# A change to a kernel

A Trainium2 kernel in Tile for eight cores. Each change is traced through the code before it is run; then its result is given, and at the end why.

## The inputs

From the reference program:

~~~python
kernel_name = 'mk_conv_seq_d1_conv_nhwc512_a6ee92'
_drawn_inputs = setup_float32
def setup_float32(seed: int = 0):
    np.random.seed(seed)
    _w = jnp.asarray
    def _rec_inputs():
        import jax
        import jax.numpy as jnp
        _gk = jax.random.key(0)
        x = 7.22e-05 + 1 * jax.random.normal(jax.random.fold_in(_gk, 1), (16, 32, 32, 512), jnp.float32)
        return x
    x = _rec_inputs()
    def _L0_conv_setup():
        import jax, jax.numpy as jnp
        import numpy as np
        N_HEADS = 8
        D_HEAD = 64
        SCALE = D_HEAD ** (-0.5)
        key = jax.random.key(0)
        k1, k2, k3 = jax.random.split(key, 3)
        B, H, W, C = (16, 32, 32, 512)
        ft = jax.random.normal(k1, (B, H, W, C), dtype=jnp.float32)
        w_qkv = jax.random.normal(k2, (C, N_HEADS * D_HEAD * 3), dtype=jnp.float32) * C ** (-0.5)
        b_qkv = jnp.zeros((N_HEADS * D_HEAD * 3,), dtype=jnp.float32)
        w_out = jax.random.normal(k3, (N_HEADS * D_HEAD, C), dtype=jnp.float32) * (N_HEADS * D_HEAD) ** (-0.5)
        b_out = jnp.zeros((C,), dtype=jnp.float32)
        return {'ft': ft, 'w_qkv': w_qkv, 'b_qkv': b_qkv, 'w_out': w_out, 'b_out': b_out}
    _L0_conv_all = _L0_conv_setup()
    _L0_conv_in = {k: v for k, v in _L0_conv_all.items() if k in ('w_qkv', 'b_qkv', 'w_out', 'b_out', )}
    del _L0_conv_all
    return {
        "x": x,
        "L0_conv_w_qkv": _L0_conv_in["w_qkv"],
        "L0_conv_b_qkv": _L0_conv_in["b_qkv"],
        "L0_conv_w_out": _L0_conv_in["w_out"],
        "L0_conv_b_out": _L0_conv_in["b_out"],
    }
def setup_float32(seed=0):
    import zlib
    import numpy as np
    out = dict(_drawn_inputs(seed))
    spreads = {'L0_conv_b_qkv': (0.0, 0.1), 'L0_conv_b_out': (0.0, 0.1)}
    factors = {}
    for name, (base, spread) in spreads.items():
        noise = np.random.default_rng([zlib.crc32(name.encode()), seed]).standard_normal(out[name].shape)
        drawn = base * np.exp(spread * noise) if base else spread * noise
        out[name] = jnp.asarray(drawn.astype(out[name].dtype))
    for name, factor in factors.items():
        out[name] = (out[name] * factor).astype(out[name].dtype)
    return out
def setup_inputs():
    return {k: jnp.asarray(v).astype(jnp.bfloat16) for k, v in setup_float32(0).items()}
~~~

## The kernel

This version passes the check below.

~~~python
from concourse import mybir
from concourse.libnrt import PhysicalAddress, get_dma_mask_from_physical, logical_to_physical_core_id
from concourse.masks import make_identity
BF = mybir.dt.bfloat16
F32 = mybir.dt.float32
ALU = mybir.AluOpType
ACTF = mybir.ActivationFunctionType
ET = mybir.EngineType
NB = 2
NH = 8
NP = 4
D = 64
SCALE = D ** -0.5
RMIN, RMAX = 1e-30, 1e25
def input_shard_spec():
    return {"x": (("core_a", "core_b", "hbm"), None, None, None)}
def kernel(tc, ins, outs):
    nc = tc.nc
    x = ins["x"]
    wqkv, bqkv = ins["L0_conv_w_qkv"], ins["L0_conv_b_qkv"]
    wout, bout = ins["L0_conv_w_out"], ins["L0_conv_b_out"]
    out = outs[0]
    xv = x[:, :, :, :].rearrange("b h w c -> (b h w) c").rearrange("(t p) c -> p t c", p=128)
    ov = out[:, :, :, :].rearrange("b h w c -> (b h w) c").rearrange("(r t p) c -> r t p c", r=8, p=128)
    stages = [(2 * s, 2) for s in range(7)] + [(14, 1), (15, 1)]
    stage_of = {t0 + n - 1: s for s, (t0, n) in enumerate(stages)}
    wv = wqkv[:, :].rearrange("(cc p) n -> p cc n", p=128)
    wov = wout[:, :].rearrange("(cc p) n -> p cc n", p=128)
    HALF = (slice(0, 64), slice(64, 128))
    land2 = nc.dram_tensor("reland", [7, 16, 128, 512], BF)
    land = [nc.dram_tensor(f"land{s}", [7, n, 128, 512], BF) for s, (t0, n) in enumerate(stages)]
    with tc.sbuf_pool(name="const", bufs=1) as cst, tc.sbuf_pool(name="work", bufs=2) as wk, \
            tc.psum_pool(name="psum", bufs=2) as ps, \
            tc.collective(replica_groups=[list(range(8))],
                          shared_outs=[t[:, :, :, :] for t in land] + [land2[:, :, :, :], (flags := cst.tile([128, 8, 16], BF, name="flags"))[:]],
                          sems=len(stages) + 2) as coll:
        mm = nc.tensor.matmul
        xs = [[cst.tile([128, 4, 512], BF, name=f"x{b}{h}") for h in range(2)] for b in range(NB)]
        w = [cst.tile([128, 4, 384], BF, name=f"w{p}") for p in range(NP)]
        wo = cst.tile([128, 4, 512], BF, name="wo")
        brow4 = cst.tile([4, 384], BF, name="brow4")
        brow = cst.tile([4, 2, 128], BF, name="brow")
        bvrow = cst.tile([1, 8, 64], BF, name="bvrow")
        borow = cst.tile([1, 512], BF, name="borow")
        ident = cst.tile([128, 128], BF, name="ident")
        make_identity(nc, ident[:])
        def loadw(eng, p):
            eng.dma_start(out=w[p][:], in_=wv[:, :, 384 * p:384 * p + 384])
        for t2 in range(2):
            nc.sync.dma_start(out=xs[0][0][:, 2 * t2:2 * t2 + 2, :], in_=xv[:, 2 * t2:2 * t2 + 2, :])
        loadw(nc.scalar, 0)
        nc.scalar.dma_start(out=brow4[:], in_=bqkv[:].rearrange("(p n) -> p n", p=NP))
        nc.scalar.dma_start(out=bvrow[:], in_=bqkv[:].rearrange("(o h t d) -> t o h d", o=1, h=8, t=3)[2])
        nc.scalar.dma_start(out=borow[:], in_=bout[:].rearrange("(o n) -> o n", o=1))
        nc.sync.dma_start(out=xs[0][1][:], in_=xv[:, 4:8, :])
        for p in range(1, NP):
            loadw(nc.sync, p)
        for h in range(2):
            nc.sync.dma_start(out=xs[1][h][:], in_=xv[:, 8 + 4 * h:12 + 4 * h, :])
        nc.sync.dma_start(out=wo[:], in_=wov)
        warm = cst.tile([128, 640], BF, name="warm")
        nc.vector.memset(warm[:], 0.0)
        ones = cst.tile([1, 128], BF, name="ones")
        nc.vector.memset(ones[:], 1.0)
        bias = cst.tile([128, 2, 4], F32, name="bias")
        bvb = cst.tile([128, 512], F32, name="bvb")
        bob = cst.tile([128, 512], F32, name="bob")
        wqk = [cst.tile([128, 4, 2, 128], BF, name=f"wqk{p}") for p in range(NP)]
        xT = [[cst.tile([128, 4, 512], BF, name=f"xT{b}{h}", tag=f"xT{h}") for h in range(2)] for b in range(NB)]
        QT = [[[cst.tile([128, 512], BF, name=f"q{b}{p}{h}") for h in range(2)] for p in range(NP)] for b in range(NB)]
        KT = [[[cst.tile([128, 512], BF, name=f"k{b}{p}{h}") for h in range(2)] for p in range(NP)] for b in range(NB)]
        V = [[[cst.tile([128, 4, 2, D + 1], BF, name=f"v{b}{p}{h}") for h in range(2)] for p in range(NP)] for b in range(NB)]
        R = [[cst.tile([128, 2, 512], BF, name=f"r{b}{q}") for q in range(4)] for b in range(NB)]
        xb = [[cst.tile([128, 512], F32, name=f"xb{b}{t}") for t in range(8)] for b in range(NB)]
        rc = cst.tile([128, 36, 4], F32, name="rc")
        nc.vector.memset(rc[:], 1.0)
        onecol = cst.tile([128, 1], BF, name="onecol")
        nc.vector.memset(onecol[:], 1.0)
        for b in range(NB):
            for p in range(NP):
                for h in range(2):
                    nc.gpsimd.memset(V[b][p][h][:, :, :, D:D + 1], 1.0)
        def acc():
            return ps.tile([128, 512], F32, name="f", tag="f")
        def accb():
            return ps.tile([128, 1024], BF, name="fb", tag="f")
        def f_xT(b, h, t2, eng=None):
            a = accb()
            d = a[:].rearrange("p (c n) -> p c n", c=4)
            for t in range(2):
                for cc in range(4):
                    nc.tensor.transpose(d[:, cc, t * 128:t * 128 + 128], xs[b][h][:, 2 * t2 + t, cc * 128:cc * 128 + 128], ident[:])
            dst = xT[b][h][:, :, 256 * t2:256 * t2 + 256]
            if eng is nc.scalar:
                nc.scalar.copy(dst, d)
            else:
                nc.vector.tensor_copy(dst, d)
            yield
        def f_qk(b, p, kind, h, eng=None):
            a = acc()
            for cc in range(4):
                mm(a[:], lhsT=wqk[p][:, cc, kind, :], rhs=xT[b][h][:, cc, :], start=cc == 0, stop=cc == 3)
                if cc == 1:
                    yield
            dst = (QT, KT)[kind][b][p][h][:]
            if eng is nc.scalar:
                nc.scalar.activation(dst, a[:], ACTF.Identity, bias=bias[:, kind, p:p + 1])
            else:
                nc.vector.tensor_scalar_add(dst, a[:], bias[:, kind, p:p + 1])
            yield
        def f_v(b, p, h):
            a = acc()
            wsel = w[p][:].rearrange("p c (h t d) -> p c h t d", h=2, t=3)
            for t in range(4):
                for cc in range(4):
                    mm(a[:, t * 128:t * 128 + 128], lhsT=xT[b][h][:, cc, t * 128:t * 128 + 128], rhs=wsel[:, cc, :, 2, :],
                       start=t == 0 and cc == 0, stop=cc == 3, skip_group_check=True)
                if t == 1:
                    yield
            nc.vector.tensor_tensor(V[b][p][h][:, :, :, 0:D], a[:].rearrange("p (t h d) -> p t h d", t=4, h=2),
                                    bvb[:, 128 * p:128 * p + 128].rearrange("p (h d) -> p h d", h=2).unsqueeze(1).to_broadcast([128, 4, 2, D]), op=ALU.add)
            yield
        def run(gen):
            for _ in gen:
                pass
        RT = {}
        made = {}
        slot = [0]
        mine = {}
        def f_rT(b, t0, n):
            a = accb()
            d = a[:, 0:512 * n].rearrange("p (t c n) -> p t c n", t=n, c=4)
            for t in range(n):
                for hc in range(4):
                    nc.tensor.transpose(d[:, t, hc, :], R[b][(t0 + t) // 2][:, (t0 + t) % 2, hc * 128:hc * 128 + 128], ident[:])
            rt = wk.tile([128, n, 4, 128], BF, name="rt", tag="rt", bufs=3, padded_shape=[128, 2, 4, 128])
            nc.vector.tensor_copy(rt[:], d)
            for t in range(n):
                RT[b, t0 + t] = rt[:, t]
                made[b, t0 + t] = slot[0]
            yield
        def f_out(b, t, redo=None):
            s = next(i for i, (t0, n) in enumerate(stages) if t0 <= 8 * b + t < t0 + n)
            t0, n = stages[s]
            j = 8 * b + t - t0
            if j == 0 and redo is None:
                mine[s] = wk.tile([128, n, 512], BF, name="mine", tag="mine", bufs=9, padded_shape=[128, 2, 512])
            a = acc()
            for hc in range(4):
                mm(a[:], lhsT=RT[b, t][:, hc, :], rhs=wo[:, hc, :], start=hc == 0, stop=hc == 3)
                if hc == 1:
                    yield
            nc.vector.tensor_tensor(mine[s][:, j, :] if redo is None else redo, a[:], xb[b][t][:], op=ALU.add)
            if j == n - 1 and redo is None:
                send(s)
            yield
        def root_args(arm):
            root_phys = logical_to_physical_core_id(arm.logical - arm.logical % 8, arm.node_id_4)
            root = PhysicalAddress.from_phys(root_phys, node_id=arm.node_id_4)
            return dict(pid=root.pnc, routing_id=root.rid, dma_engine_mask=get_dma_mask_from_physical(arm.pa.phys, root_phys))
        def root_inc(arm):
            root_phys = logical_to_physical_core_id(arm.logical, arm.node_id_4)
            srcs = [logical_to_physical_core_id(arm.logical + r, arm.node_id_4) for r in range(1, 8)]
            return sum(bin(get_dma_mask_from_physical(src, root_phys)).count("1") for src in srcs)
        def send(s):
            t0, n = stages[s]
            for arm in tc.SwitchCoreId([ET.Pool, ET.SP], n=256):
                rank = arm.logical % 8
                if rank:
                    coll.remote_dma(land[s][rank - 1].rearrange("t p c -> p t c"), mine[s][:], remote_sem=coll.sems[s], **root_args(arm))
                else:
                    if s == 0:
                        coll.wait_entry_barrier(synchronizes=[t[:, :, :, :] for t in land])
                    nc.sync.dma_start(out=ov[0, t0:t0 + n].rearrange("t p c -> p t c"), in_=mine[s][:])
                    coll.wait_inc(coll.sems[s], root_inc(arm), acquire=[land[s][:, :, :, :]])
                    nc.sync.dma_start(out=ov[1:8, t0:t0 + n].rearrange("r t (a p) c -> r t a (p c)", p=16),
                                      in_=land[s][:, :, :, :].rearrange("r t (a p) c -> r t a (p c)", p=16))
        def guard_send():
            lim = cst.tile([128, 2], F32, name="lim")
            bad = cst.tile([128, 2], F32, name="bad")
            myflag = cst.tile([128, 16], BF, name="myflag")
            rcf = rc[:].rearrange("p a b -> p (a b)")
            nc.vector.tensor_reduce(lim[:, 0:1], rcf, axis=mybir.AxisListType.X, op=ALU.min)
            nc.vector.tensor_reduce(lim[:, 1:2], rcf, axis=mybir.AxisListType.X, op=ALU.max)
            nc.vector.tensor_single_scalar(bad[:, 0:1], lim[:, 0:1], RMIN, op=ALU.is_ge)
            nc.vector.tensor_single_scalar(bad[:, 1:2], lim[:, 1:2], RMAX, op=ALU.is_le)
            nc.vector.tensor_tensor(bad[:, 0:1], bad[:, 0:1], bad[:, 1:2], op=ALU.mult)
            nc.vector.tensor_scalar(out=myflag[:], in0=bad[:, 0:1].to_broadcast([128, 16]), scalar1=-1.0, scalar2=1.0, op0=ALU.mult, op1=ALU.add)
            coll.remote_dma_broadcast_einops(flags[:], myflag[:], remote_sem=coll.sems[len(stages)], repeat="R p f -> S p R f")
        def guard_recv():
            coll.wait_inc(coll.sems[len(stages)], 16, acquire=[flags[:]])
            anyf = cst.tile([128, 1], BF, name="anyf")
            nc.vector.tensor_reduce(anyf[:], flags[:].rearrange("p r f -> p (r f)"), axis=mybir.AxisListType.X, op=ALU.max)
            tot = ps.tile([1, 1], F32, name="tot", tag="av")
            mm(tot[:], lhsT=anyf[:], rhs=onecol[:], start=True, stop=True)
            toti = cst.tile([1, 1], mybir.dt.int32, name="toti")
            nc.vector.tensor_copy(toti[:], tot[:])
            return nc.values_load(toti[0:1, 0:1], min_val=0, max_val=128)
        def safe_path():
            for b in range(NB):
                for p in range(NP):
                    for h in range(2):
                        for t in range(8):
                            s = ps.tile([128, 1024], F32, name="s2", tag="s")
                            for kh in range(2):
                                mm(s[:, 512 * kh:512 * kh + 512], lhsT=QT[b][p][t // 4][HALF[h], t % 4 * 128:t % 4 * 128 + 128],
                                   rhs=KT[b][p][kh][HALF[h], :], start=True, stop=True)
                            mx = wk.tile([128, 2], F32, name="mx", tag="mx")
                            nc.vector.tensor_reduce(mx[:, 0:1], s[:], axis=mybir.AxisListType.X, op=ALU.max)
                            nc.vector.tensor_single_scalar(mx[:, 1:2], mx[:, 0:1], -SCALE, op=ALU.mult)
                            pq = wk.tile([128, 1024], BF, name="pq", tag="P", bufs=5)
                            nc.scalar.activation(pq[:], s[:], ACTF.Exp, scale=SCALE, bias=mx[:, 1:2])
                            a = accb()
                            for kt in range(8):
                                nc.tensor.transpose(a[:, kt * 128:kt * 128 + 128], pq[:, kt * 128:kt * 128 + 128], ident[:])
                            pt = wk.tile([128, 1024], BF, name="pt", tag="P", bufs=5)
                            nc.vector.tensor_copy(pt[:], a[:])
                            o = ps.tile([128, D + 1], F32, name="o2", tag="av")
                            for kt in range(8):
                                mm(o[:], lhsT=pt[:, kt * 128:kt * 128 + 128], rhs=V[b][p][kt // 4][:, kt % 4, h, :], start=kt == 0, stop=kt == 7)
                            r = wk.tile([128, 1], F32, name="r2", tag="r2")
                            nc.vector.reciprocal(r[:], o[:, D:D + 1])
                            c = (2 * p + h) * D
                            nc.vector.tensor_scalar_mul(R[b][t // 2][:, t % 2, c:c + D], o[:, 0:D], r[:])
                for t in range(0, 8, 2):
                    run(f_rT(b, t, 2))
                    for i in (t, t + 1):
                        run(f_out(b, i, xs[b][i // 4][:, i % 4, :]))
            for arm in tc.SwitchCoreId([ET.Pool, ET.SP], n=256):
                rank = arm.logical % 8
                sem = coll.sems[len(stages) + 1]
                for j in range(4):
                    src = xs[j // 2][j % 2]
                    if rank:
                        coll.remote_dma(land2[rank - 1, 4 * j:4 * j + 4].rearrange("t p c -> p t c"), src[:], remote_sem=sem, **root_args(arm))
                    else:
                        nc.sync.dma_start(out=ov[0, 4 * j:4 * j + 4].rearrange("t p c -> p t c"), in_=src[:])
                if rank == 0:
                    coll.wait_inc(sem, 4 * root_inc(arm), acquire=[land2[:, :, :, :]])
                    nc.sync.dma_start(out=ov[1:8], in_=land2[:, :, :, :])
        units = [(0, p, 2 * q, 2) for p in range(NP) for q in range(4)]
        units += [(1, p, 2 * q, 2) for p in range(NP) for q in range(2)]
        units += [(1, p, 4, 2) for p in range(NP)]
        units += [(1, p, t, 1) for t in (6, 7) for p in range(NP)]
        steps = [(u, j) for u in range(len(units)) for j in range(2 * units[u][3])]
        P = {}
        AV = {}
        ready = {}
        def qk(i):
            u, j = steps[i]
            b, p, t0, n = units[u]
            nk = 4 // n
            s = ps.tile([128, 2, nk, 128 * n], F32, name="s", tag="s")
            for k in range(nk):
                kt = nk * j + k
                for h in range(2):
                    mm(s[:, h, k, :], lhsT=KT[b][p][kt // 4][HALF[h], kt % 4 * 128:kt % 4 * 128 + 128],
                       rhs=QT[b][p][t0 // 4][HALF[h], t0 % 4 * 128:t0 % 4 * 128 + 128 * n], start=True, stop=True, skip_group_check=True)
            P[i] = wk.tile([128, 2, nk, 128 * n], BF, name="P", tag="P", bufs=5)
            nc.scalar.activation(P[i][:].rearrange("p a b c -> p (a b c)"), s[:].rearrange("p a b c -> p (a b c)"), ACTF.Exp, scale=SCALE)
        def av(i, g):
            u, j = steps[i]
            b, p, t0, n = units[u]
            nk = 4 // n
            if j == 0:
                AV[u] = ps.tile([128, n, 2, D + 1], F32, name="av", tag="av")
            a = AV[u]
            pt = P.pop(i)
            for k in range(nk):
                kt = nk * j + k
                for t in range(n):
                    for h in range(2):
                        mm(a[:, t, h, :], lhsT=pt[:, h, k, t * 128:t * 128 + 128], rhs=V[b][p][kt // 4][:, kt % 4, h, :],
                           start=kt == 0 and t == 0 and h == 0, stop=kt == 7, skip_group_check=True)
            if kt == 7:
                r = rc[:, u, 0:2 * n].rearrange("p (t h) -> p t h", t=n)
                nc.vector.reciprocal(r, a[:, :, :, D])
                nc.vector.tensor_tensor(R[b][t0 // 2][:, t0 % 2:t0 % 2 + n].rearrange("p t (h d) -> p t h d", h=8)[:, :, 2 * p:2 * p + 2, :], a[:, :, :, 0:D],
                                        r.unsqueeze(3).to_broadcast([128, n, 2, D]), op=ALU.mult)
                if p == 3:
                    ready[b, t0] = g
        fill = []
        credit = 0.0
        def add(dl, cost, fn, *a, rel=None):
            gen = fn(*a)
            for _ in range(2 if cost == 1 else 1):
                fill.append((dl, min(cost, .5), gen, rel, a[:2] if fn is f_out else None))
        def fillers(g, want):
            nonlocal credit
            slot[0] += 1
            while fill:
                dl, cost, gen, rel, src = fill[0]
                if not want(dl):
                    break
                if rel is not None and (rel not in ready or g <= ready[rel]):
                    credit = min(credit, .5)
                    break
                if src is not None and made[src] == slot[0]:
                    break
                fill.pop(0)
                next(gen)
                credit -= cost
        def pair(b, p, c0):
            add(c0 - 1, 1, f_qk, b, p, 0, 0)
            add(c0 - 1, 1, f_qk, b, p, 1, 0)
            add(c0, 1, f_qk, b, p, 1, 1)
            add(c0, 1, f_v, b, p, 0)
            add(c0 + 1, 1, f_v, b, p, 1)
        for c2 in range(2):
            add(0, .5, f_xT, 0, 1, c2)
        pair(0, 0, 0)
        del fill[2:6]
        add(3, 1, f_qk, 0, 0, 0, 1)
        for p in range(1, 4):
            pair(0, p, 8 * p)
            add(8 * p + 3, 1, f_qk, 0, p, 0, 1)
        for h in range(2):
            for c2 in range(2):
                add(29, .5, f_xT, 1, h, c2)
        for p in range(4):
            pair(1, p, 32 + 4 * p)
        for p in range(4):
            add(47 + 2 * p, 1, f_qk, 1, p, 0, 1)
        for b, t0, n, dl in [(0, 0, 2, 35), (0, 2, 2, 38), (0, 4, 2, 41), (0, 6, 2, 45), (1, 0, 2, 50), (1, 2, 2, 54), (1, 4, 2, 59), (1, 6, 1, 62), (1, 7, 1, 999)]:
            add(dl, .25 * n, f_rT, b, t0, n, rel=(b, t0))
            for t in range(n):
                add(dl, 1, f_out, b, t0 + t, rel=(b, t0))
        fill.sort(key=lambda f: f[0])
        with tc.manual_schedule(engines={ET.PE, ET.Activation, ET.DVE}):
            wm = ps.tile([128, 512], F32, name="wm", tag="av")
            for _ in range(6):
                mm(wm[:], lhsT=warm[:, 0:128], rhs=warm[:, 128:640], start=True, stop=True)
            run(f_xT(0, 0, 0))
            run(f_xT(0, 0, 1, nc.scalar))
            nc.vector.tensor_copy(wqk[0][:].rearrange("p c t (h d) -> p c t h d", h=2), w[0][:].rearrange("p c (h t d) -> p c t h d", h=2, t=3)[:, :, 0:2])
            q0, k0 = f_qk(0, 0, 0, 0), f_qk(0, 0, 1, 0, nc.scalar)
            next(q0)
            next(k0)
            nc.vector.tensor_copy(brow[:].rearrange("p t (h d) -> p t h d", h=2), brow4[:].rearrange("p (h t d) -> p t h d", h=2, t=3)[:, 0:2])
            bp = ps.tile([128, 2, 4], BF, name="bp", tag="av")
            for t in range(2):
                nc.tensor.transpose(bp[:, t, :], brow[:, t, :], ident[0:4, 0:4])
            nc.vector.tensor_copy(bias[:], bp[:])
            next(q0)
            next(k0)
            for row, dst in ((bvrow[:].rearrange("o h d -> o (h d)"), bvb), (borow[:], bob)):
                bb = ps.tile([128, 512], F32, name="bb", tag="av")
                mm(bb[:], lhsT=ones[:], rhs=row, start=True, stop=True)
                nc.vector.tensor_copy(dst[:], bb[:])
            for b in range(NB):
                for t in range(8):
                    nc.gpsimd.tensor_tensor(xb[b][t][:], xs[b][t // 4][:, t % 4, :], bob[:], op=ALU.add)
            NC = len(steps) // 2
            for g in range(NC + 1):
                for i in (2 * g, 2 * g + 1):
                    if g < NC:
                        qk(i)
                rate = tot = 0.0
                for dl, cost, *_r in fill:
                    tot += cost
                    if dl < 900:
                        rate = max(rate, tot / max(1, dl - g + 1))
                credit += rate
                fillers(g, lambda dl: dl <= g)
                for i in (2 * g - 2, 2 * g - 1):
                    if i >= 0:
                        av(i, g)
                if g < 3:
                    for p in (g + 1,):
                        nc.vector.tensor_copy(wqk[p][:].rearrange("p c t (h d) -> p c t h d", h=2), w[p][:].rearrange("p c (h t d) -> p c t h d", h=2, t=3)[:, :, 0:2])
                fillers(g, lambda dl: credit >= .5)
            guard_send()
            for dl, cost, gen, rel, src in fill:
                next(gen)
        with tc.If(guard_recv() > 0):
            safe_path()
~~~

## The check

Each version is built for the chip and then run in the instruction-level simulator with its race detector on. The run must end, and the outputs must be finite and agree with the reference within bounds. A version can fail by a data race, a semaphore race, a deadlock, NaN or inf, wrong values, a read of memory that it has not written, or a refusal by the build. The simulator fills memory that was never written with NaN and refuses most reads of bytes that still belong to an earlier tile. Tile gives a tile its slot at its first write; tiles of one tag take their slots in the order in which the code first writes them, while other ready work may be reordered; a deadlock over slots is found when the kernel is built.

## Change 1, to the kernel above

~~~diff
--- before.py
+++ after.py
@@ -280,32 +280,31 @@
                 if p == 3:
                     ready[b, t0] = g
         fill = []
-        credit = 0.0
-        def add(dl, cost, fn, *a, rel=None):
+        def add(dl, cost, fn, *a, rel=0):
             gen = fn(*a)
             for _ in range(2 if cost == 1 else 1):
-                fill.append((dl, min(cost, .5), gen, rel, a[:2] if fn is f_out else None))
-        def fillers(g, want):
-            nonlocal credit
-            slot[0] += 1
-            while fill:
-                dl, cost, gen, rel, src = fill[0]
-                if not want(dl):
-                    break
-                if rel is not None and (rel not in ready or g <= ready[rel]):
-                    credit = min(credit, .5)
-                    break
-                if src is not None and made[src] == slot[0]:
-                    break
-                fill.pop(0)
-                next(gen)
-                credit -= cost
+                fill.append((dl, min(cost, .5), gen, rel))
+        def place(ncyc, late):
+            level = .5
+            while True:
+                todo = list(fill)
+                plan = [[] for _ in range(ncyc)]
+                for g in reversed(range(ncyc)):
+                    room = level if g < late else .5
+                    while todo and todo[-1][0] >= g and (room >= todo[-1][1] - .01 or any(f[3] >= g for f in todo)):
+                        piece = todo.pop()
+                        room -= piece[1]
+                        plan[g].insert(0, piece)
+                if not todo:
+                    print(level, [len(x) for x in plan]); return plan
+                level += .125
         def pair(b, p, c0):
-            add(c0 - 1, 1, f_qk, b, p, 0, 0)
-            add(c0 - 1, 1, f_qk, b, p, 1, 0)
-            add(c0, 1, f_qk, b, p, 1, 1)
-            add(c0, 1, f_v, b, p, 0)
-            add(c0 + 1, 1, f_v, b, p, 1)
+            r = p if b == 0 else 20
+            add(c0 - 1, 1, f_qk, b, p, 0, 0, rel=r)
+            add(c0 - 1, 1, f_qk, b, p, 1, 0, rel=r)
+            add(c0, 1, f_qk, b, p, 1, 1, rel=r)
+            add(c0, 1, f_v, b, p, 0, rel=r)
+            add(c0 + 1, 1, f_v, b, p, 1, rel=r)
         for c2 in range(2):
             add(0, .5, f_xT, 0, 1, c2)
         pair(0, 0, 0)
@@ -313,7 +312,7 @@
         add(3, 1, f_qk, 0, 0, 0, 1)
         for p in range(1, 4):
             pair(0, p, 8 * p)
-            add(8 * p + 3, 1, f_qk, 0, p, 0, 1)
+            add(8 * p + 3, 1, f_qk, 0, p, 0, 1, rel=p)
         for h in range(2):
             for c2 in range(2):
                 add(29, .5, f_xT, 1, h, c2)
@@ -321,10 +320,11 @@
             pair(1, p, 32 + 4 * p)
         for p in range(4):
             add(47 + 2 * p, 1, f_qk, 1, p, 0, 1)
-        for b, t0, n, dl in [(0, 0, 2, 35), (0, 2, 2, 38), (0, 4, 2, 41), (0, 6, 2, 45), (1, 0, 2, 50), (1, 2, 2, 54), (1, 4, 2, 59), (1, 6, 1, 62), (1, 7, 1, 999)]:
-            add(dl, .25 * n, f_rT, b, t0, n, rel=(b, t0))
+        for b, t0, n, r, dl in [(0, 0, 2, 27, 35), (0, 2, 2, 29, 38), (0, 4, 2, 31, 41), (0, 6, 2, 33, 45), (1, 0, 2, 47, 50), (1, 2, 2, 49, 54),
+                                (1, 4, 2, 57, 60), (1, 6, 1, 61, 63)]:
+            add(dl - 1, .25 * n, f_rT, b, t0, n, rel=r)
             for t in range(n):
-                add(dl, 1, f_out, b, t0 + t, rel=(b, t0))
+                add(dl, 1, f_out, b, t0 + t, rel=r + 1)
         fill.sort(key=lambda f: f[0])
         with tc.manual_schedule(engines={ET.PE, ET.Activation, ET.DVE}):
             wm = ps.tile([128, 512], F32, name="wm", tag="av")
@@ -351,26 +351,24 @@
                 for t in range(8):
                     nc.gpsimd.tensor_tensor(xb[b][t][:], xs[b][t // 4][:, t % 4, :], bob[:], op=ALU.add)
             NC = len(steps) // 2
+            plan = place(NC, 56) + [[]]
             for g in range(NC + 1):
                 for i in (2 * g, 2 * g + 1):
                     if g < NC:
                         qk(i)
-                rate = tot = 0.0
-                for dl, cost, *_r in fill:
-                    tot += cost
-                    if dl < 900:
-                        rate = max(rate, tot / max(1, dl - g + 1))
-                credit += rate
-                fillers(g, lambda dl: dl <= g)
+                first = [f for j, f in enumerate(plan[g]) if f[0] == g or j < len(plan[g]) // 2]
+                for f in first:
+                    next(f[2])
                 for i in (2 * g - 2, 2 * g - 1):
                     if i >= 0:
                         av(i, g)
                 if g < 3:
                     for p in (g + 1,):
                         nc.vector.tensor_copy(wqk[p][:].rearrange("p c t (h d) -> p c t h d", h=2), w[p][:].rearrange("p c (h t d) -> p c t h d", h=2, t=3)[:, :, 0:2])
-                fillers(g, lambda dl: credit >= .5)
+                for f in plan[g][len(first):]:
+                    next(f[2])
             guard_send()
-            for dl, cost, gen, rel, src in fill:
-                next(gen)
+            run(f_rT(1, 7, 1))
+            run(f_out(1, 7))
         with tc.If(guard_recv() > 0):
             safe_path()
~~~

### Trace

1. Hunks, in the diff's order.
 - `credit` and `fillers` go. `add` takes `rel=0` and stores `(dl, cost, gen, rel)`. The new `place(ncyc, late)` assigns every piece to a cycle, working backwards. It touches no memory itself, but it decides the emission order around PSUM tags `f`, `s`, `av` and work tags `rt`, `mine`.
 - `pair` gives `rel=r`: p for batch 0 and 20 for batch 1 (QT, KT, V, wqk).
 - The batch 0 `f_qk(0, p, 0, 1)` gets `rel=p`.
 - The `f_rT`/`f_out` list gets integer `rel` values, moves some deadlines, and drops the (1,7) entry.
 - The main loop uses `plan[g]`, split into `first` and the rest.
 - The tail runs `f_rT(1, 7, 1)` and `f_out(1, 7)` directly.

2. Names and tuples. `place` reads index 0 (dl), 1 (cost) and 3 (rel); the loop calls `next(f[2])`, the generator. `credit` has no reader left. `ready` and `made` are still written (`ready[b, t0] = g`, `made[b, t0 + t] = slot[0]`), and `slot = [0]` stays above `f_rT`, so no name is missing. `del fill[2:6]` runs after two single-piece `f_xT` adds and removes the four pieces of the two `f_qk` that the warm-up runs through `q0`, `k0`. The count is right.

3. Pieces per generator. `add` appends two pieces for cost 1, otherwise one. `f_qk` yields at `cc == 1` and at the end; `f_v` at `t == 1` and at the end; `f_out` at `hc == 1` and at the end. `f_xT` and `f_rT` yield once, and their costs are .5 or .25. Every generator therefore reaches its final write, and none meets StopIteration.

4. Does `place` end? Units: 28 with n=2 take two cycles each (0 to 55) and 8 with n=1 take one each (56 to 63), so 128 steps and NC = 64. At g = 0 the clause `any(f[3] >= g for f in todo)` holds whenever `todo` is nonempty, since rel is at least 0. All remaining deadlines are at least 0 too, since the -1 pieces were deleted. So the first level, .5, already returns a complete plan. The cost is bunching, not a missing piece.

5. Does the plan respect deadlines and releases? A piece is popped only under `todo[-1][0] >= g`, so it lands no later than its dl. At g = rel, everything behind a piece with that rel has dl at least as large, so all of it is forced out by then; no piece lands before its rel. Concatenating the cycles gives exactly the sorted `fill`.

6. The plan at level .5, worked backwards:
 - Cycle 63 and 62: halves of `f_out(1,6)`. Cycle 61: `f_rT(1,6)`. Cycles 60, 59 and 58 (two pieces): outs of tiles 4 and 5. Cycle 57: `f_rT(1,4)`.
 - Cycles 54 to 51: outs of (1,2) and (1,3). Cycle 50: their `f_rT`. Cycle 48 is forced by rel 48 and holds seven pieces: four outs, two of Q h1 p2, one of Q h1 p3. Cycle 47: `f_rT(1,0)`.
 - Cycles 32, 30 and 28 hold bunches, forced by outs of batch 0. Cycle 20 holds the four p=0 batch 1 Q/K pieces. Cycles 19 to 16 hold the four `f_xT(1, ...)`.
 - Cycles 15 to 4 hold the p=3 batch 0 pieces; cycle 2 holds eleven p=2 pieces; cycle 1 all twelve of p=1; cycle 0 ten pieces of p=0.

7. Does a score matmul read Q or K before it is written? `qk(i)` comes first in a cycle, so its operands need dl at most the cycle minus one. Batch 0 pair p starts at 8p: Q h0 and K h0 have dl 8p-1. K h1 is used from j=2, at cycle 8p+1, with dl 8p. Q h1 is used at 8p+4, with dl 8p+3. Batch 1 pair p starts at 32+4p with dl 31+4p, and the t0=4 unit starts at 48+2p with dl 47+2p. Every case holds.

8. V: `av` for cycle 8p is emitted in cycle 8p+1 and needs V h0 (dl 8p). V h1 is needed in 8p+2 and has dl 8p+1. The 32+4p starts give the same distances. Closed by the `add(c0, 1, f_v...)` and `add(c0 + 1, 1, f_v...)` lines.

9. Could cycle 1 read `wqk[1]` unwritten, now that p=1 moves so early? The copy of `wqk[g+1]` is emitted in cycle g after `av`. `wqk[1]` is emitted in cycle 0 and `wqk[2]` in cycle 1, while rel keeps their readers at cycle 1 and 2 or later. `wqk[3]` comes in cycle 2, and its first reader lands in cycle 4. `f_v` reads `w[p]` directly, loaded by DMA earlier in the code, and Tile orders a read after its load.

10. `xT{h}` has one slot shared by both batches. Does `xT[1][h]` overwrite `xT[0][h]` too early, or wait for a later reader? All batch 0 pieces have dl at most 27; `f_xT(1, ...)` has 29. The last batch 0 reader is in cycle 15 and the first overwrite in cycle 16. The release depends only on earlier instructions, so there is neither stale data nor a slot cycle.

11. R before transpose. R[0][q] is complete with unit 12+q, whose `av` is in cycle 26+2q: 26, 28, 30, 32. The `f_rT` rels are 27, 29, 31, 33. For batch 1, units 22, 23, 27 and 31 finish in cycles 46, 48, 56 and 60, against rels 47, 49, 57, 61. Unit 35 finishes in cycle 64, where `plan` has its extra `[]`; the tail `f_rT(1, 7, 1)` follows. `f_out` has rel r+1 and sorts behind its `f_rT`, so `RT[b, t]` exists.

12. Is `first` a prefix, as `plan[g][len(first):]` assumes? Pieces in a cycle ascend in dl and none has dl below g, so those with dl == g lead. In cycle 0 the six dl 0 pieces lead (half of ten is five), leaving four. No piece is run twice or skipped.

13. Slots and banks. The two pieces of a generator are adjacent in `fill`, so at most one `f` accumulator is open during the loop, against two slots. A half left open between cycles sees only `s` and `av` tiles, in other banks. The Trainium skill says a `first_mm` clears bits only in its own bank and quadrants, so partial sums survive. `rt` goes transpose then its outs, one live group against three slots. `mine` has nine stages and nine buffers. P holds at most four live tiles of five after `qk`.

14. Sends. Stages still go out in order 0 to 8, each by the f_out with `j == n - 1`; stage 7 leaves in cycle 63, stage 8 in the tail after `guard_send`. No semaphore or increment is altered. Stage 0's send moves with cycle 28, after input loads and `xb` are already emitted, so a wait on SP or Pool holds back no input load and no `xb` add. `guard_send` still follows the `av` of cycle 64, which writes the last `rc` entries.

15. Weighing: the bunching at cycles 0 to 2, 28 to 32 and 48 costs time but breaks no order. The riskiest new access is the early read of `wqk[p]`, closed by `rel=r` with `r = p` for batch 0 and the copy in cycle p-1. The shared `xT` slot is closed by the dl sort. No fault found; the forecast is a pass.

Verdict before the run: it passes the check (chance of passing: 92 in 100).

### Result

The version passed the check.

## Why change 1 passed

A near version read memory that it had not written, or went out of bounds:

~~~text
concourse.bass_interp.WorkerFailure: Worker process crashed during simulation: 1 (exit code 1), 2 (exit code 1), 3 (exit code 1), 4 (exit code 1), 5 (exit code 1), 6 (exit code 1), 7 (exit code 1), 8 (exit code 1)
Worker 1 raised RuntimeError: Attempt to read data for sbuf tensor wqk1_146 (id: 27) accessed memory that's uninitialized
(The other workers' errors are in this exception's `raised`, and on stderr.)
~~~

From that version to this one:

~~~diff
--- before.py
+++ after.py
@@ -281,5 +281,4 @@
                     ready[b, t0] = g
         fill = []
-        credit = 0.0
         def add(dl, cost, fn, *a, rel=0):
             gen = fn(*a)
@@ -293,17 +292,18 @@
                 for g in reversed(range(ncyc)):
                     room = level if g < late else .5
-                    while todo and todo[-1][0] >= g and (room >= todo[-1][1] - .01 or todo[-1][3] >= g):
+                    while todo and todo[-1][0] >= g and (room >= todo[-1][1] - .01 or any(f[3] >= g for f in todo)):
                         piece = todo.pop()
                         room -= piece[1]
                         plan[g].insert(0, piece)
                 if not todo:
-                    return plan
+                    print(level, [len(x) for x in plan]); return plan
                 level += .125
         def pair(b, p, c0):
-            add(c0 - 1, 1, f_qk, b, p, 0, 0)
-            add(c0 - 1, 1, f_qk, b, p, 1, 0)
-            add(c0, 1, f_qk, b, p, 1, 1)
-            add(c0, 1, f_v, b, p, 0)
-            add(c0 + 1, 1, f_v, b, p, 1)
+            r = p if b == 0 else 20
+            add(c0 - 1, 1, f_qk, b, p, 0, 0, rel=r)
+            add(c0 - 1, 1, f_qk, b, p, 1, 0, rel=r)
+            add(c0, 1, f_qk, b, p, 1, 1, rel=r)
+            add(c0, 1, f_v, b, p, 0, rel=r)
+            add(c0 + 1, 1, f_v, b, p, 1, rel=r)
         for c2 in range(2):
             add(0, .5, f_xT, 0, 1, c2)
@@ -313,5 +313,5 @@
         for p in range(1, 4):
             pair(0, p, 8 * p)
-            add(8 * p + 3, 1, f_qk, 0, p, 0, 1)
+            add(8 * p + 3, 1, f_qk, 0, p, 0, 1, rel=p)
         for h in range(2):
             for c2 in range(2):
~~~

The easiest place to break is the start of the loop. `wqk[p]` is copied in cycle p-1, under `if g < 3:` and after `av`, while the backward plan pushes surplus pieces to the earliest cycle it may use. `rel=r` with `r = p` for batch 0, and `rel=p` on the second Q half, keep pair p at cycle p or later. The clause `any(f[3] >= g for f in todo)` empties everything behind a piece whose release is reached. Cycle 1 then holds the twelve p=1 pieces, after the copy in cycle 0.

The near version left these pieces at `rel=0` and tested only `todo[-1][3] >= g`. Recounted at level .5, its cycle 0 gets 54 pieces. The first 27 precede the copy of `wqk[1]`: the two `f_xT(0, 1, ...)`, eight of p=0, all twelve of p=1 and five of p=2. The first p=1 `f_qk` reads `wqk[1]` unwritten, which the message names as `wqk1_146`.

The same weak clause would also put `f_rT(1, 0, 2)` in cycle 46, before the `av` of cycle 46 finishes that part of R (not run). The rule comes from the code and the message: each read must be emitted after its write.

The trace in hindsight. The forecast was right. Step 9 decided it, on the plan of step 6 and the release argument of step 5. Recounted, that plan holds: ten pieces in cycle 0, twelve in 1, eleven in 2, the p=3 pieces in 4 to 15, the batch 1 transposes of x in 16 to 19, seven in 48. The R finish cycles 26 to 32, 46, 48, 56, 60 and 64 also hold. Two sentences are too wide, and neither changes the verdict. Step 6 calls all ten pieces of cycle 0 p=0, but two of them are `f_xT(0, 1, ...)`. Step 10 says that all batch 0 pieces have dl at most 27, but that holds only for the readers and writers of `xT[0]`: the batch 0 `f_rT` and `f_out` have 34 to 45, and they do not touch `xT`. The result settles the doubts over early `wqk` reads and the shared `xT` slots in the simulator; a chip was not run.

To carry over. When a scheduler places work backwards from deadlines, check each piece's release against the cycle that emits its producer, and check that the release test covers pieces hidden behind a later one with no release.
